# A change to a kernel

A Trainium2 kernel in raw Bass. Each change is traced through the code before it is run; then its result is given, and at the end why.

## The inputs

From the reference program:

~~~python
kernel_name = 'mk_adj_preln_d2_adj_r2_8d4df4'
~~~

The reference program's inputs, by name, type and shape:

~~~text
x: float32 [64, 128, 128]
adj: int32 [64, 128, 128]
nodemask: float32 [64, 128]
L0_gnn_W_fwd: float32 [128, 128]
L0_gnn_W_bwd: float32 [128, 128]
L0_gnn_W_loop: float32 [128, 128]
L0_gnn_Wg_fwd: float32 [128, 128]
L0_gnn_Wg_bwd: float32 [128, 128]
L0_gnn_Wg_loop: float32 [128, 128]
L0_gnn_b_fwd: float32 [39, 128]
L0_gnn_b_bwd: float32 [39, 128]
L0_gnn_b_loop: float32 [1, 128]
L0_gnn_bg_fwd: float32 [39, 128]
L0_gnn_bg_bwd: float32 [39, 128]
L0_gnn_bg_loop: float32 [1, 128]
L1_gnn_W_w: float32 [128, 128]
L1_gnn_W_b: float32 [128]
L1_gnn_Q_w: float32 [128, 128]
L1_gnn_Q_b: float32 [128]
L1_gnn_K_w: float32 [128, 128]
L1_gnn_K_b: float32 [128]
~~~

## The kernel

This version passes the check below. Parts that the changes do not touch are left out, as marked.

~~~python
from contextlib import ExitStack
import concourse.bass as bass
from concourse import mybir
F32 = mybir.dt.float32
BF16 = mybir.dt.bfloat16
I32 = mybir.dt.int32
ALU = mybir.AluOpType
ACT = mybir.ActivationFunctionType
AX = mybir.AxisListType
B, N, D = 64, 128, 128
PER = 4
GROUPS = B // PER
W = PER * D
RING = 4
RELS = 39
EPS = 1e-5
SLOPE = 0.2
SCALE = 1.0 / float(D) ** 0.5
MASKED = -(2.0 ** 100)
SPREAD = 32
PLAIN_SUM = 0.25 * W
CONSTANTS = 7
NAMES = (
    "stats0 rstd0 xn0 h0_turned h0T hg tanh vals onehot agg x1 stats1 rstd1 xn1 h1_turned h1T v vT hw hwS "
    "masked scores logits p p_turned pT pv rinv att y counted bn0 bn1 var_eps0 var_eps1 steep extra att_half y_half"
).split()
DMA_NAMES = ("x_in", "adj_in", "y_out")
OPEN = {"p_turned": 1, "pv": 1, "scores": 1, "p": 2, "att": 2, "pT": 1, "rinv": 1, "logits": 1, "y": 2, "y_out": 16}
def semaphores(sem, tag):
    S = {name: sem(f"{tag}_{name}") for name in NAMES}
    return S | {name: [sem(f"{tag}_{name}{r}") for r in range(RING)] for name in DMA_NAMES}
def start_counts(engine, S, *names):
    for name in names:
        for sem in S[name] if name in DMA_NAMES else [S[name]]:
            engine.sem_inc(sem, OPEN[name])
def wait(engine, S, name, value, at=None):
    if isinstance(value, int) and value <= 0:
        return
    engine.wait_ge(S[name] if at is None else S[name][at], value + OPEN.get(name, 0))
def apart(engine, j, passed):
    if not isinstance(j, int):
        engine.sem_inc(passed, 1)
def lin(j, c, per=1, plus=0):
    if isinstance(j, int):
        return per * (4 * j + c) + plus
    k = per * c + plus
    return j * (4 * per) + k if k else j * (4 * per)
def dma_round(j, c):
    r = c // RING + 1
    if isinstance(j, int):
        return 16 * (j + r)
    return j * 16 + 16 * r
def has(j, c):
    return not isinstance(j, int) or 0 <= c < GROUPS
def is_last(j, g):
    return isinstance(j, int) and g == GROUPS - 1
def ends(j, c, after):
    return isinstance(j, int) and c == GROUPS - 1 + after
def slots(engine, run, earliest, latest, first=None):
    full = -earliest
    loops = (GROUPS - latest - full) // RING
    for c in range(-latest if first is None else first, full):
        run(0, c)
    with engine.Fori(0, loops, 1) as j:
        for u in range(RING):
            run(j, full + u)
    for c in range(full + RING * loops, GROUPS - earliest):
        run(0, c)
def build(nc, t, out):
# ... lines 70 to 72 left out
    with ExitStack() as ctx:
        def sb(name, shape, dt=F32):
            return ctx.enter_context(nc.sbuf_tensor(name, shape, dt))
        def bank(name, cols=512):
            return ctx.enter_context(nc.psum_tensor(name, [128, cols], F32))
        def sem(name):
            return ctx.enter_context(nc.semaphore(name))
        pool_of_tiles = sb("pool_of_tiles", [128, 20 * W])
        tiles = iter(range(20))
        def ring(count):
            return [pool_of_tiles[:, k * W:(k + 1) * W] for k in (next(tiles) for _ in range(count))]
        x = ring(RING)
        adj = [sb(f"adj{r}", [128, W], I32) for r in range(RING)]
        x1 = ring(RING)
        y = ring(RING)
        two = range(2)
        xn0 = ring(2)
        xn1 = ring(2)
        h0T = ring(2)
        h1T = ring(2)
        th = [sb(f"th{r}", [128, W]) for r in two]
        vals = [sb(f"vals{r}", [128, W]) for r in two]
        onehot = [sb(f"onehot{r}", [128, W]) for r in two]
        masked = [sb(f"masked{r}", [128, W], BF16) for r in two]
        vT = [sb(f"vT{r}", [128, W]) for r in two]
        hW = [sb(f"hW{r}", [128, PER, D + 1]) for r in two]
        steep = sb("steep", [128, W])
        logits = [sb(f"logits{r}", [128, W]) for r in two]
# ... lines 101 to 103 left out
        rinv = [sb(f"rinv{r}", [128, PER]) for r in two]
        pT = [sb(f"pT{r}", [128, W]) for r in two]
        att = [sb(f"att{r}", [128, W]) for r in two]
        bn = [sb(f"bn{k}", [128, PER, 6]) for k in two]
        mv = [sb(f"mv{k}", [128, PER, 2]) for k in two]
        var_eps = [sb(f"var_eps{k}", [128, PER]) for k in two]
        rstd = [sb(f"rstd{k}", [128, PER]) for k in two]
        counted = sb("counted", [128, GROUPS])
        counted_out = sb("counted_out", [128, W], BF16)
        ident = sb("ident", [128, 128])
        masker = sb("masker", [128, 128], BF16)
        spread = sb("spread", [128, 128], BF16)
        unused = sb("unused", [128, PER])
        minus_half = sb("minus_half", [128, PER])
        W_loop, Wg_loop, Q_w, K_w = (sb(n, [128, 128]) for n in ("W_loop", "Wg_loop", "Q_w", "K_w"))
        W_wb = sb("W_wb", [128, D + 1])
        qk_b = sb("qk_b", [128, 2])
        WgT, QwT, KwT = (sb(n, [128, 128]) for n in ("WgT", "QwT", "KwT"))
        A = sb("A", [128, 128])
        C = sb("C", [128, 128])
# ... lines 124 to 126 left out
        w_hw = sb("w_hw", [128, D + 1])
        w_v = sb("w_v", [128, 128])
        v_bias = sb("v_bias", [128, 1])
        rows = sb("rows", [128, 3 * D + 1])
        rest = sb("rest", [128, 3 * D + 1])
        high = sb("high", [128, 3 * D + 1], BF16)
        middle = sb("middle", [128, 3 * D + 1], BF16)
        parts = sb("parts", [128, 3 * D + 1], BF16)
        over = sb("over", [128, GROUPS])
        over_row = sb("over_row", [128, 1])
        flag = sb("flag", [1, 1], I32)
# ... lines 138 to 142 left out
        extra = sb("extra", [128, B * D])
# ... lines 144 to 156 left out
        lifted = sb("lifted", [128, 2 * D])
        gvals = sb("gvals", [128, 2 * D])
        half_hot = sb("half_hot", [128, 2 * D])
        zeros = sb("zeros", [128, D], BF16)
        constants = sem("constants")
        passed = sem("passed")
        b_hg = bank("b_hg", 1024)
# ... lines 164 to 169 left out
        hg_view = b_hg[:, :].rearrange("p (b k) -> p b k", b=PER)
        def graph(tile, b):
            return tile[:, b * D:(b + 1) * D]
        def twice(row):
            return row.unsqueeze(1).to_broadcast([128, 2, row.shape[1]])
        def by_graph(tile):
            return tile[:, :].rearrange("p (b k) -> p b k", b=PER)
        def load_x(sp, S, j, c):
            r = c % RING
            wait(sp, S, "x1", lin(j, c, plus=-RING + 1))
            sp.dma_start(x[r][:, :].rearrange("p (b d) -> p b d", b=PER), x_dram[lin(j, c)]).then_inc(S["x_in"][r], 16)
        def load_adj(sp, S, j, c):
            r = c % RING
            wait(sp, S, "masked", lin(j, c, plus=-RING + 1))
            wait(sp, S, "counted", lin(j, c, plus=-RING + 1))
            sp.dma_start(adj[r][:, :].rearrange("p (b d) -> p b d", b=PER), adj_dram[lin(j, c)])\
              .then_inc(S["adj_in"][r], 16)
        def sync_store(sp, S, j, c):
            r = c % RING
            wait(sp, S, "y", lin(j, c, plus=1))
            sp.dma_start(out_dram[lin(j, c)], y[r][:, :].rearrange("p (b d) -> p b d", b=PER)).then_inc(S["y_out"][r], 16)
# ... lines 191 to 197 left out
        def sync_program(sp, S, weights=False):
# ... lines 199 to 221 left out
            for r in range(RING):
                stores = GROUPS // RING + (1 if r == (GROUPS - 1) % RING else 0)
                wait(sp, S, "y_out", 16 * stores, r)
        def mask(pool, S, j, g):
            if has(j, g):
                r = g % 2
                wait(pool, S, "scores", lin(j, g, plus=-1))
                apart(pool, j, passed)
                pool.tensor_scalar(masked[r][:, :], adj[g % RING][:, :], 0.0, None, ALU.is_equal)\
                    .then_inc(S["masked"], 1)
        def one_hot(pool, S, j, g):
            if has(j, g):
                r = g % 2
                pool.wait_ge(S["adj_in"][g % RING], dma_round(j, g))
                wait(pool, S, "agg", lin(j, g, plus=-1))
                apart(pool, j, passed)
                pool.tensor_scalar(onehot[r][:, :], adj[g % RING][:, :], 1.0, None, ALU.is_equal)\
                    .then_inc(S["onehot"], 1)
        def add_attention(pool, S, j, g):
            if has(j, g):
                r = g % RING
                wait(pool, S, "att", lin(j, g, plus=1))
                wait(pool, S, "y_out", dma_round(j, g - RING), r)
                pool.tensor_tensor(y[r][:, :], att[g % 2][:, :], x1[r][:, :], ALU.add).then_inc(S["y"], 1)
        def inverse_deviation(pool, S, j, g, k):
            if has(j, g):
                pool.wait_ge(S[f"stats{k}"], lin(j, g, plus=1))
                apart(pool, j, passed)
                pool.tensor_scalar(var_eps[k][:, :], mv[k][:, :, 1], EPS, None, ALU.add)\
                    .then_inc(S[f"var_eps{k}"], 1)
                pool.wait_ge(S[f"var_eps{k}"], lin(j, g, plus=1))
                pool.tensor_tensor(rstd[k][:, :], var_eps[k][:, :], minus_half[:, :], ALU.pow)\
                    .then_inc(S[f"rstd{k}"], 1)
        def pool_slot(pool, S, j, c):
            mask(pool, S, j, c)
            one_hot(pool, S, j, c + 1)
            inverse_deviation(pool, S, j, c + 2, 0)
            inverse_deviation(pool, S, j, c, 1)
            if not is_last(j, c - 3):
                add_attention(pool, S, j, c - 3)
        def pool_program(pool, S):
            start_counts(pool, S, "y")
            slots(pool, lambda j, c: pool_slot(pool, S, j, c), -3, 2)
        def relu_first(act, S, j, g):
            if has(j, g):
                r = g % 2
                act.wait_ge(S["h0_turned"], lin(j, g, plus=1))
                wait(act, S, "hg", lin(j, g, plus=-1))
                nc.scalar.activation(h0T[r][:, :], b_v[:, :], ACT.Relu).then_inc(S["h0T"], 1)
        def relu_second(act, S, j, g):
            if has(j, g):
                r = g % 2
                act.wait_ge(S["h1_turned"], lin(j, g, plus=1))
                wait(act, S, "scores", lin(j, g, plus=-1))
                nc.scalar.activation(h1T[r][:, :], b_h1[:, :], ACT.Relu).then_inc(S["h1T"], 1)
        def sum_bank(j, g):
            return b_v if is_last(j, g) else b_pv
        def attention(act, S, j, g):
            if has(j, g):
                r = g % 2
                wait(act, S, "pv", lin(j, g, plus=1))
                wait(act, S, "rinv", lin(j, g, plus=1))
                wait(act, S, "y", lin(j, g, plus=-1))
                for b in range(PER):
                    ins = nc.scalar.activation(graph(att[r], b), graph(sum_bank(j, g), b), ACT.Relu,
                                               scale=rinv[r][:, b:b + 1])
                    if is_last(j, g) and b % 2 == 1:
                        ins.then_inc(S["att_half"], 1)
                if not is_last(j, g):
                    ins.then_inc(S["att"], 1)
        def v_to_sbuf(act, S, j, g):
            if has(j, g):
                r = g % 2
                act.wait_ge(S["v"], lin(j, g, plus=1))
                wait(act, S, "scores", lin(j, g, plus=-1))
                nc.scalar.activation(vT[r][:, :], b_v[:, :], ACT.Identity, bias=v_bias[:, 0:1]).then_inc(S["vT"], 1)
        def count_plain(act, S, j, g):
            if has(j, g):
                act.wait_ge(S["adj_in"][g % RING], dma_round(j, g))
                wait(act, S, "counted", lin(j, g))
                col = lin(j, g)
                at = counted[:, col:col + 1] if isinstance(col, int) else counted[:, bass.ds(col, 1)]
                nc.scalar.activation(counted_out[:, :], adj[g % RING][:, :], ACT.Square, bias=minus_half[:, 0:1],
                                     accum_out=at).then_inc(S["counted"], 1)
        def hw_to_sbuf(act, S, j, g):
            if has(j, g):
                r = g % 2
                act.wait_ge(S["hw"], lin(j, g, plus=1))
                wait(act, S, "pv", lin(j, g, plus=-1))
                wait(act, S, "logits", lin(j, g, PER, -PER))
                nc.scalar.activation(hW[r][:, :, :], hg_view[:, :, 0:D + 1], ACT.Copy).then_inc(S["hwS"], 1)
        def pT_to_sbuf(act, S, j, g):
            if has(j, g):
                r = g % 2
                wait(act, S, "p_turned", lin(j, g, plus=1))
                wait(act, S, "pv", lin(j, g, plus=-1))
                nc.scalar.activation(pT[r][:, :], b_pT[:, :], ACT.Copy).then_inc(S["pT"], 1)
        def exponentials(act, S, j, g):
            if has(j, g):
                r = g % 2
                wait(act, S, "p_turned", lin(j, g, plus=-1))
                wait(act, S, "rinv", lin(j, g, plus=-1))
                for b in range(PER):
                    wait(act, S, "logits", lin(j, g, PER, b + 1))
                    ins = nc.scalar.activation(graph(p[r], b), graph(logits[r], b), ACT.Exp,
                                               bias=neg_max[r][:, b:b + 1], scale=-1.0, accum_out=p_sum[r][:, b:b + 1])
                ins.then_inc(S["p"], 1)
        def gate_tanh(act, S, j, g):
            if has(j, g):
                r = g % 2
                act.wait_ge(S["hg"], lin(j, g, plus=1))
                wait(act, S, "vals", lin(j, g, plus=-1))
                nc.scalar.activation(by_graph(th[r]), hg_view[:, :, D:2 * D], ACT.Tanh, scale=0.5).then_inc(S["tanh"], 1)
        def scalar_slot(act, S, j, c):
            if ends(j, c, 1):
                attention(act, S, j, c - 3)
                relu_second(act, S, j, c - 1)
                exponentials(act, S, j, c - 2)
                v_to_sbuf(act, S, j, c - 1)
                hw_to_sbuf(act, S, j, c - 1)
                pT_to_sbuf(act, S, j, c - 2)
                count_plain(act, S, j, c - 1)
                exponentials(act, S, j, c - 1)
                return
            if ends(j, c, 2):
                pT_to_sbuf(act, S, j, c - 2)
                attention(act, S, j, c - 3)
                return
            relu_first(act, S, j, c + 1)
            relu_second(act, S, j, c - 1)
            attention(act, S, j, c - 3)
            v_to_sbuf(act, S, j, c - 1)
            count_plain(act, S, j, c - 1)
            hw_to_sbuf(act, S, j, c - 1)
            pT_to_sbuf(act, S, j, c - 2)
            if not ends(j, c, 0):
                exponentials(act, S, j, c - 1)
            gate_tanh(act, S, j, c + 1)
        def norm_stats(dve, S, j, g, tile, k):
            for b in range(PER):
                ins = nc.vector.bn_stats(bn[k][:, b, :], graph(tile, b))
            ins.then_inc(S[f"bn{k}"], 1)
            dve.wait_ge(S[f"bn{k}"], lin(j, g, plus=1))
            apart(dve, j, passed)
            for b in range(PER):
                ins = nc.vector.bn_aggr(mv[k][:, b, :], bn[k][:, b, :])
            ins.then_inc(S[f"stats{k}"], 1)
        def norm_apply(tile_out, tile, k):
            for b in range(PER):
                ins = nc.vector.tensor_scalar(graph(tile_out, b), graph(tile, b), mv[k][:, b, 0:1],
                                              rstd[k][:, b:b + 1], ALU.subtract, ALU.mult)
            return ins
        def first_norm_stats(dve, S, j, g):
            if has(j, g):
                dve.wait_ge(S["x_in"][g % RING], dma_round(j, g))
                norm_stats(dve, S, j, g, x[g % RING], 0)
        def first_norm(dve, S, j, g):
            if has(j, g):
                dve.wait_ge(S["rstd0"], lin(j, g, plus=1))
                wait(dve, S, "h0_turned", lin(j, g, plus=-1))
                norm_apply(xn0[g % 2], x[g % RING], 0).then_inc(S["xn0"], 1)
        def second_norm(dve, S, j, g):
            if has(j, g):
                dve.wait_ge(S["rstd1"], lin(j, g, plus=1))
                wait(dve, S, "h1_turned", lin(j, g, plus=-1))
                norm_apply(xn1[g % 2], x1[g % RING], 1).then_inc(S["xn1"], 1)
        def scores_to_logits(dve, S, j, g):
            if has(j, g):
                r = g % 2
                wait(dve, S, "p", lin(j, g, plus=-1))
                dve.wait_ge(S["hwS"], lin(j, g, plus=1))
                wait(dve, S, "scores", lin(j, g, plus=1))
                for b in range(PER + 1):
                    if b < PER:
                        nc.vector.tensor_scalar(graph(steep, b), graph(b_e, b), SLOPE - 1.0, hW[r][:, b, D:D + 1],
                                                ALU.mult, ALU.max).then_inc(S["steep"], 1)
                    if b >= 1:
                        dve.wait_ge(S["steep"], lin(j, g, PER, b))
                        apart(dve, j, passed)
                        nc.vector.tensor_tensor_reduce(graph(logits[r], b - 1), graph(b_e, b - 1), graph(steep, b - 1),
                                                       -1.0, 3.0e38, ALU.add, ALU.min,
                                                       neg_max[r][:, b - 1:b]).then_inc(S["logits"], 1)
        def gated_values(dve, S, j, g):
            if has(j, g):
                r = g % 2
                dve.wait_ge(S["tanh"], lin(j, g, plus=1))
                wait(dve, S, "agg", lin(j, g, plus=-1))
                nc.vector.scalar_tensor_tensor(by_graph(vals[r]), by_graph(th[r]), 1.0, hg_view[:, :, 0:D],
                                               ALU.add, ALU.mult).then_inc(S["vals"], 1)
        def residual(dve, S, j, g, extra=None):
            if has(j, g):
                r = g % RING
                dve.wait_ge(S["agg"], lin(j, g, plus=1))
                wait(dve, S, "y", lin(j, g, plus=-RING + 1))
                if extra is None:
                    nc.vector.scalar_tensor_tensor(x1[r][:, :], b_agg[:, :], 0.0, x[r][:, :], ALU.max, ALU.add)\
                        .then_inc(S["x1"], 1)
                else:
                    at = lin(j, g, W)
                    more = extra[:, at:at + W] if isinstance(at, int) else extra[:, bass.ds(at, W)]
                    nc.vector.tensor_tensor(steep[:, :], b_agg[:, :], more, ALU.add).then_inc(S["extra"], 1)
                    dve.wait_ge(S["extra"], lin(j, g, plus=1))
                    nc.vector.scalar_tensor_tensor(x1[r][:, :], steep[:, :], 0.0, x[r][:, :], ALU.max, ALU.add)\
                        .then_inc(S["x1"], 1)
        def invert_sums(dve, S, j, g):
            if has(j, g):
                r = g % 2
                wait(dve, S, "p", lin(j, g, plus=1))
                wait(dve, S, "att", lin(j, g, plus=-1))
                nc.vector.reciprocal(rinv[r][:, :], p_sum[r][:, :]).then_inc(S["rinv"], 1)
        def second_norm_stats(dve, S, j, g):
            if has(j, g):
                r = g % RING
                dve.wait_ge(S["x1"], lin(j, g, plus=1))
                norm_stats(dve, S, j, g, x1[r], 1)
        def add_last_attention(dve, S):
            g = GROUPS - 1
            r = g % RING
            wait(dve, S, "y_out", dma_round(0, g - RING), r)
            for half in range(2):
                dve.wait_ge(S["att_half"], half + 1)
                s = slice(half * W // 2, (half + 1) * W // 2)
                nc.vector.tensor_tensor(y[r][:, s], att[g % 2][:, s], x1[r][:, s], ALU.add).then_inc(S["y_half"], 1)
        def vector_slot(dve, S, j, c, extra=None):
            if ends(j, c, 1):
                second_norm(dve, S, j, c - 1)
                scores_to_logits(dve, S, j, c - 2)
            else:
                scores_to_logits(dve, S, j, c - 2)
                second_norm(dve, S, j, c - 1)
            gated_values(dve, S, j, c)
            first_norm_stats(dve, S, j, c + 2)
            residual(dve, S, j, c, extra)
            invert_sums(dve, S, j, c - 2)
            second_norm_stats(dve, S, j, c)
            first_norm(dve, S, j, c + 2)
            if ends(j, c, 2):
                add_last_attention(dve, S)
        def turn(bank_, tile):
            for b in range(PER):
                ins = nc.tensor.transpose(graph(bank_, b), graph(tile, b), ident[:, :])
            return ins
        def keep_busy(products):
            for _ in range(products):
                nc.tensor.matmul(b_h1[:, :].rearrange("p (b k) -> p b k", b=PER), spread[:, :],
                                 spread[:, :].unsqueeze(1).to_broadcast([128, PER, 128]), start=True, stop=True)
        def gates_products(pe, S, j, g):
            if has(j, g):
                r = g % 2
                pe.wait_ge(S["h0T"], lin(j, g, plus=1))
                wait(pe, S, "hwS", lin(j, g, plus=-1))
                for b in range(PER):
                    if b % 2 == 0:
                        nc.tensor.matmul(hg_view[:, b:b + 2, :], spread[:, :], twice(parts[:, 0:2 * D]),
                                         start=True, stop=False)
                    ins = nc.tensor.matmul(hg_view[:, b, :], graph(h0T[r], b), w_hg[:, :], start=False, stop=b % 2 == 1)
                ins.then_inc(S["hg"], 1)
        def turn_first_norm(pe, S, j, g):
            if has(j, g):
                pe.wait_ge(S["xn0"], lin(j, g, plus=1))
                wait(pe, S, "vT", lin(j, g, plus=-2))
                turn(b_v, xn0[g % 2]).then_inc(S["h0_turned"], 1)
# ... lines 484 to 508 left out
        def hw_product(pe, S, j, g):
            if has(j, g):
                r = g % 2
                pe.wait_ge(S["vals"], lin(j, g, plus=2) if not isinstance(j, int) else min(g + 2, GROUPS))
                for b in range(PER):
                    if b % 2 == 0:
                        nc.tensor.matmul(hg_view[:, b:b + 2, 0:D + 1], spread[:, :], twice(parts[:, 2 * D:3 * D + 1]),
                                         start=True, stop=False)
                    ins = nc.tensor.matmul(hg_view[:, b, 0:D + 1], graph(h1T[r], b), w_hw[:, :], start=False,
                                           stop=b % 2 == 1)
                ins.then_inc(S["hw"], 1)
        def scores_product(pe, S, j, g):
            if has(j, g):
                r = g % 2
                pe.wait_ge(S["masked"], lin(j, g, plus=1))
                wait(pe, S, "logits", lin(j, g, PER))
                pe.wait_ge(S["vT"], lin(j, g, plus=1))
                nc.tensor.matmul(b_e[:, :], masker[:, :], masked[r][:, :], start=True, stop=False)
                for b in range(PER):
                    ins = nc.tensor.matmul(graph(b_e, b), graph(vT[r], b), graph(h1T[r], b), start=False,
                                           stop=b == PER - 1)
                ins.then_inc(S["scores"], 1)
# ... lines 531 to 539 left out
        def tensor_slot(pe, S, j, c):
            if ends(j, c, 1):
                turn_second_norm(pe, S, j, c - 1)
                v_product(pe, S, j, c - 1)
                hw_product(pe, S, j, c - 1)
                turn_p(pe, S, j, c - 2)
                scores_product(pe, S, j, c - 1)
                weighted_sum(pe, S, j, c - 2)
                keep_busy(6)
                return
            turn_second_norm(pe, S, j, c - 1)
            turn_p(pe, S, j, c - 2)
            if ends(j, c, 2):
                keep_busy(4)
            relational_sum(pe, S, j, c)
            v_product(pe, S, j, c - 1)
            hw_product(pe, S, j, c - 1)
            scores_product(pe, S, j, c - 1)
            gates_products(pe, S, j, c + 1)
            turn_first_norm(pe, S, j, c + 2)
            weighted_sum(pe, S, j, c - 2)
        main = semaphores(sem, "m")
# ... lines 562 to 567 left out
        scores_folded = sem("scores_folded")
        folded = sem("folded")
        flagged = sem("flagged")
# ... lines 571 to 577 left out
        def load_biases(sp):
            sp.dma_start(W_wb[:, D:D + 1], t["L1_gnn_W_b"].unsqueeze(1)).then_inc(scores_in, 16)
            sp.dma_start(qk_b[:, 0:1], t["L1_gnn_Q_b"].unsqueeze(1)).then_inc(scores_in, 16)
            sp.dma_start(qk_b[:, 1:2], t["L1_gnn_K_b"].unsqueeze(1)).then_inc(scores_in, 16)
        block = nc.Block()
        with block:
            @block.sync
            def _(sp):
                sync_program(sp, main, True)
            @block.gpsimd
            def _(pool):
                pool.memset(ident[:, :], 0.0).then_inc(constants, 1)
                pool.memset(masker[:, :], 0.0).then_inc(constants, 1)
                pool.memset(spread[:, :], 1.0 / SPREAD).then_inc(constants, 1)
                pool.memset(minus_half[:, :], -0.5).then_inc(constants, 1)
                pool.memset(parts[:, :], 0.0).then_inc(constants, 1)
                pool.wait_ge(constants, 2)
                for m, fill in ((ident, 1.0), (masker, MASKED)):
                    pool.affine_select(out=m[:, :], in_=m[:, :], compare_op=ALU.not_equal, fill=fill, base=0,
                                       pattern=[[-1, 128]], channel_multiplier=1).then_inc(constants, 1)
                pool.wait_ge(constants, CONSTANTS)
                pool_program(pool, main)
            @block.scalar
            def _(act):
# ... lines 602 to 611 left out
                nc.scalar.activation(w_hg[:, D:2 * D], b_agg[:, 0:D], ACT.Copy).then_inc(gates_folded, 1)
                start_counts(act, main, "p", "att", "pT")
                relu_first(act, main, 0, 0)
                gate_tanh(act, main, 0, 0)
                act.wait_ge(turned, 4)
                nc.scalar.activation(A[:, :], b_pv[:, 0:D], ACT.Copy)
                nc.scalar.activation(C[:, :], b_pv[:, 2 * D:3 * D], ACT.Copy)
# ... lines 619 to 627 left out
                nc.scalar.activation(w_hw[:, D:D + 1], b_pv[:, D + 1:D + 2], ACT.Copy,
                                     scale=SCALE * (1.0 - SLOPE)).then_inc(scores_folded, 1)
                gate_tanh(act, main, 0, 1)
                s = slice(3 * D, 3 * D + 1)
                act.wait_ge(scores_folded, 3)
                nc.scalar.activation(high[:, s], rows[:, s], ACT.Copy).then_inc(scores_folded, 1)
                act.wait_ge(scores_folded, 4)
                nc.scalar.activation(rest[:, s], high[:, s], ACT.Identity, bias=rows[:, s], scale=-1.0)\
                    .then_inc(scores_folded, 1)
                act.wait_ge(scores_folded, 5)
                nc.scalar.activation(middle[:, s], rest[:, s], ACT.Copy).then_inc(scores_folded, 1)
                act.wait_ge(constants, CONSTANTS)
                act.wait_ge(scores_folded, 6)
                nc.scalar.activation(parts[0:32, s], high[0:32, s], ACT.Copy)
                nc.scalar.activation(parts[32:64, s], middle[32:64, s], ACT.Copy)
                nc.scalar.activation(parts[64:96, s], middle[64:96, s], ACT.Identity, bias=rest[64:96, s],
                                     scale=-1.0).then_inc(scores_folded, 1)
                slots(act, lambda j, c: scalar_slot(act, main, j, c), -3, 1, first=1)
            @block.vector
            def _(dve):
                start_counts(dve, main, "rinv", "logits")
                first_norm_stats(dve, main, 0, 0)
                s = slice(0, 3 * D)
                dve.wait_ge(rows_in, 48)
                nc.vector.tensor_scalar(rows[:, 0:D], rows[:, 0:D], 0.5, None, ALU.mult).then_inc(folded, 1)
                dve.wait_ge(folded, 1)
                nc.vector.tensor_copy(high[:, s], rows[:, s]).then_inc(folded, 1)
                dve.wait_ge(folded, 2)
                nc.vector.tensor_tensor(rest[:, s], rows[:, s], high[:, s], ALU.subtract).then_inc(folded, 1)
                dve.wait_ge(folded, 3)
                nc.vector.tensor_copy(middle[:, s], rest[:, s]).then_inc(folded, 1)
                first_norm(dve, main, 0, 0)
                dve.wait_ge(constants, CONSTANTS)
                dve.wait_ge(folded, 4)
                nc.vector.tensor_copy(parts[0:32, s], high[0:32, s])
                nc.vector.tensor_copy(parts[32:64, s], middle[32:64, s])
                nc.vector.tensor_tensor(parts[64:96, s], rest[64:96, s], middle[64:96, s], ALU.subtract)\
                    .then_inc(folded, 1)
                first_norm_stats(dve, main, 0, 1)
                dve.wait_ge(turned, 3)
                nc.vector.tensor_copy(w_hw[:, 0:D], b_pv[:, 0:D])
                nc.vector.tensor_copy(QwT[:, :], b_pv[:, D:2 * D])
                nc.vector.tensor_copy(KwT[:, :], b_pv[:, 2 * D:3 * D]).then_inc(folded, 1)
                first_norm(dve, main, 0, 1)
                def run(j, c):
                    vector_slot(dve, main, j, c)
                    if ends(j, c, 2):
                        dve.wait_ge(main["counted"], GROUPS)
                        nc.vector.tensor_scalar(over[:, :], counted[:, :], PLAIN_SUM + 1.0, None, ALU.is_gt)\
                            .then_inc(flagged, 1)
                        dve.wait_ge(flagged, 1)
                        nc.vector.tensor_reduce(over_row[:, :], over[:, :], AX.X, ALU.max).then_inc(flagged, 1)
                slots(dve, run, -2, 2, first=0)
                dve.wait_ge(flag_turned, 1)
                nc.vector.tensor_reduce(flag[:, :], b_agg[0:1, 0:128], AX.X, ALU.max).then_inc(flagged, 1)
            @block.tensor
            def _(pe):
# ... lines 685 to 715 left out
                                 start=True, stop=True).then_inc(turned, 1)
                gates_products(pe, main, 0, 1)
                turn_first_norm(pe, main, 0, 2)
                pe.wait_ge(scores_folded, 7)
                slots(pe, lambda j, c: tensor_slot(pe, main, j, c), -2, 2, first=1)
                pe.wait_ge(flagged, 2)
                pe.wait_ge(main["x1"], GROUPS)
                nc.tensor.transpose(b_agg[0:1, 0:128], over_row[:, :], ident[:, :]).then_inc(flag_turned, 1)
        again = semaphores(sem, "a")
# ... lines 725 to 750 left out
        def relation_loads(sp, i):
            sp.dma_start(gx[:, :], t["x"][i]).then_inc(gx_in, 16)
            sp.dma_start(gadj[:, :], t["adj"][i]).then_inc(gadj_in, 16)
# ... lines 754 to 774 left out
        def scalar_again(act):
            with act.Fori(0, B, 1) as i:
                with act.Fori(0, RELS, 1) as r:
                    act.wait_ge(r_gate_in, i * RELS + r + 1)
                    nc.scalar.activation(gate[:, :], gate_in[:, :], ACT.Tanh, scale=0.5).then_inc(r_gate, 1)
            start_counts(act, again, "p", "att", "pT")
            slots(act, lambda j, c: scalar_slot(act, again, j, c), -3, 1)
        def vector_again(dve):
            nc.vector.memset(zeros[:, :], 0.0).then_inc(rel_folded, 1)
            dve.wait_ge(rel_turned, 1)
# ... lines 785 to 857 left out
            def _(sp):
                on_flag(sp, sync_again)
            @block.gpsimd
            def _(pool):
                on_flag(pool, pool_again)
            @block.scalar
            def _(act):
                on_flag(act, scalar_again)
            @block.vector
            def _(dve):
                on_flag(dve, vector_again)
            @block.tensor
            def _(pe):
                on_flag(pe, tensor_again)
_INS = ['x', 'adj', 'L0_gnn_W_fwd', 'L0_gnn_W_bwd', 'L0_gnn_W_loop', 'L0_gnn_Wg_fwd', 'L0_gnn_Wg_bwd',
        'L0_gnn_Wg_loop', 'L0_gnn_b_fwd', 'L0_gnn_b_bwd', 'L0_gnn_b_loop', 'L0_gnn_bg_fwd', 'L0_gnn_bg_bwd',
        'L0_gnn_bg_loop', 'L1_gnn_W_w', 'L1_gnn_W_b', 'L1_gnn_Q_w', 'L1_gnn_Q_b', 'L1_gnn_K_w', 'L1_gnn_K_b']
def kernel(**inputs):
# ... lines 876 to 881 left out
    for name in _INS:
        arrays[f"in_{name}"] = _np.ascontiguousarray(inputs[name])
        a = arrays[f"in_{name}"]
        aps[name] = nc.dram_tensor(f"in_{name}", a.shape, _mybir.dt.from_np(a.dtype), kind="ExternalInput").ap()
    out = nc.dram_tensor("out", (B, N, D), F32, kind="ExternalOutput").ap()
# ... lines 887 to 890 left out
~~~

## The check

Each version is built for the chip and then run in the instruction-level simulator with its race detector on. The run must end, and the outputs must be finite and agree with the reference within bounds. A version can fail by a data race, a semaphore race, a deadlock, NaN or inf, wrong values, a read of memory that it has not written, or a refusal by the build. The simulator fills memory that was never written with NaN and refuses most reads of bytes that still belong to an earlier tile. The race detector takes semaphore waits and drains, with what follows from them, as order. Queue order serves between TensorE's matmuls and transposes, except in the row-tile case below; on another engine it does not order a compute instruction's write after an earlier compute instruction's read, whatever the distance. It also counts as data races, when nothing orders them, two engines on one PSUM bank and 32-partition quadrant, reads included; two matmuls from different row tiles of one tiling mode into one bank and quadrant; and two Pool instructions in which different Q7 cores both read or both write the same 16 partitions, the cores being counted from each operand's start partition. A wait on an engine's compute instruction covers its earlier compute instructions. Most reads of SBUF or PSUM bytes last written under another tensor's name are refused, padding included.

## Change 1, to the kernel above

~~~diff
--- before.py
+++ after.py
@@ -18,11 +18,11 @@
 SCALE = 1.0 / float(D) ** 0.5
 MASKED = -(2.0 ** 100)
 SPREAD = 32
-PLAIN_SUM = 0.25 * W
-CONSTANTS = 7
+PLAIN_SUM = 1.0 * W
+CONSTANTS = 8
 NAMES = (
     "stats0 rstd0 xn0 h0_turned h0T hg tanh vals onehot agg x1 stats1 rstd1 xn1 h1_turned h1T v vT hw hwS "
-    "masked scores logits p p_turned pT pv rinv att y counted bn0 bn1 var_eps0 var_eps1 steep extra att_half y_half"
+    "masked scores logits p p_turned pT pv rinv att y bn0 bn1 neg_mean0 neg_mean1 off_one off_zero var_eps0 var_eps1 steep extra att_half y_half"
 ).split()
 DMA_NAMES = ("x_in", "adj_in", "y_out")
 OPEN = {"p_turned": 1, "pv": 1, "scores": 1, "p": 2, "att": 2, "pT": 1, "rinv": 1, "logits": 1, "y": 2, "y_out": 16}
@@ -107,14 +107,16 @@
         bn = [sb(f"bn{k}", [128, PER, 6]) for k in two]
         mv = [sb(f"mv{k}", [128, PER, 2]) for k in two]
         var_eps = [sb(f"var_eps{k}", [128, PER]) for k in two]
+        neg_mean = [sb(f"neg_mean{k}", [128, PER]) for k in two]
         rstd = [sb(f"rstd{k}", [128, PER]) for k in two]
+        squares = sb("squares", [128, 2, GROUPS])
         counted = sb("counted", [128, GROUPS])
-        counted_out = sb("counted_out", [128, W], BF16)
         ident = sb("ident", [128, 128])
         masker = sb("masker", [128, 128], BF16)
         spread = sb("spread", [128, 128], BF16)
         unused = sb("unused", [128, PER])
         minus_half = sb("minus_half", [128, PER])
+        minus_one = sb("minus_one", [128, 1])
         W_loop, Wg_loop, Q_w, K_w = (sb(n, [128, 128]) for n in ("W_loop", "Wg_loop", "Q_w", "K_w"))
         W_wb = sb("W_wb", [128, D + 1])
         qk_b = sb("qk_b", [128, 2])
@@ -128,10 +130,10 @@
         w_v = sb("w_v", [128, 128])
         v_bias = sb("v_bias", [128, 1])
         rows = sb("rows", [128, 3 * D + 1])
-        rest = sb("rest", [128, 3 * D + 1])
-        high = sb("high", [128, 3 * D + 1], BF16)
-        middle = sb("middle", [128, 3 * D + 1], BF16)
-        parts = sb("parts", [128, 3 * D + 1], BF16)
+        rest = sb("rest", [128, 2 * D])
+        high = sb("high", [128, 2 * D], BF16)
+        middle = sb("middle", [128, 2 * D], BF16)
+        parts = sb("parts", [128, 2 * D], BF16)
         over = sb("over", [128, GROUPS])
         over_row = sb("over_row", [128, 1])
         flag = sb("flag", [1, 1], I32)
@@ -157,6 +159,8 @@
         lifted = sb("lifted", [128, 2 * D])
         gvals = sb("gvals", [128, 2 * D])
         half_hot = sb("half_hot", [128, 2 * D])
+        off_one = sb("off_one", [128, W])
+        off_zero = sb("off_zero", [128, W])
         zeros = sb("zeros", [128, D], BF16)
         constants = sem("constants")
         passed = sem("passed")
@@ -181,7 +185,7 @@
         def load_adj(sp, S, j, c):
             r = c % RING
             wait(sp, S, "masked", lin(j, c, plus=-RING + 1))
-            wait(sp, S, "counted", lin(j, c, plus=-RING + 1))
+            wait(sp, S, "onehot", lin(j, c, plus=-RING + 1))
             sp.dma_start(adj[r][:, :].rearrange("p (b d) -> p b d", b=PER), adj_dram[lin(j, c)])\
               .then_inc(S["adj_in"][r], 16)
         def sync_store(sp, S, j, c):
@@ -222,43 +226,37 @@
             for r in range(RING):
                 stores = GROUPS // RING + (1 if r == (GROUPS - 1) % RING else 0)
                 wait(sp, S, "y_out", 16 * stores, r)
-        def mask(pool, S, j, g):
-            if has(j, g):
-                r = g % 2
-                wait(pool, S, "scores", lin(j, g, plus=-1))
-                apart(pool, j, passed)
-                pool.tensor_scalar(masked[r][:, :], adj[g % RING][:, :], 0.0, None, ALU.is_equal)\
-                    .then_inc(S["masked"], 1)
-        def one_hot(pool, S, j, g):
-            if has(j, g):
-                r = g % 2
-                pool.wait_ge(S["adj_in"][g % RING], dma_round(j, g))
-                wait(pool, S, "agg", lin(j, g, plus=-1))
-                apart(pool, j, passed)
-                pool.tensor_scalar(onehot[r][:, :], adj[g % RING][:, :], 1.0, None, ALU.is_equal)\
-                    .then_inc(S["onehot"], 1)
         def add_attention(pool, S, j, g):
             if has(j, g):
                 r = g % RING
                 wait(pool, S, "att", lin(j, g, plus=1))
                 wait(pool, S, "y_out", dma_round(j, g - RING), r)
                 pool.tensor_tensor(y[r][:, :], att[g % 2][:, :], x1[r][:, :], ALU.add).then_inc(S["y"], 1)
-        def inverse_deviation(pool, S, j, g, k):
-            if has(j, g):
+        def normalize(pool, S, j, g, k, tile, out):
+            if has(j, g):
+                turned_name = f"h{k}_turned"
                 pool.wait_ge(S[f"stats{k}"], lin(j, g, plus=1))
                 apart(pool, j, passed)
-                pool.tensor_scalar(var_eps[k][:, :], mv[k][:, :, 1], EPS, None, ALU.add)\
+                pool.tensor_scalar(var_eps[k][:, :], mv[k][:, :, 1], EPS, 1.0, ALU.add, ALU.mult)\
                     .then_inc(S[f"var_eps{k}"], 1)
+                pool.tensor_scalar(neg_mean[k][:, :], mv[k][:, :, 0], -1.0, 0.0, ALU.mult, ALU.add)\
+                    .then_inc(S[f"neg_mean{k}"], 1)
                 pool.wait_ge(S[f"var_eps{k}"], lin(j, g, plus=1))
                 pool.tensor_tensor(rstd[k][:, :], var_eps[k][:, :], minus_half[:, :], ALU.pow)\
                     .then_inc(S[f"rstd{k}"], 1)
+                wait(pool, S, turned_name, lin(j, g, plus=-1))
+                pool.wait_ge(S[f"neg_mean{k}"], lin(j, g, plus=1))
+                pool.wait_ge(S[f"rstd{k}"], lin(j, g, plus=1))
+                apart(pool, j, passed)
+                for b in range(PER):
+                    ins = pool.tensor_scalar(graph(out[g % 2], b), graph(tile[g % RING], b), neg_mean[k][:, b:b + 1],
+                                             rstd[k][:, b:b + 1], ALU.add, ALU.mult)
+                ins.then_inc(S[f"xn{k}"], 1)
         def pool_slot(pool, S, j, c):
-            mask(pool, S, j, c)
-            one_hot(pool, S, j, c + 1)
-            inverse_deviation(pool, S, j, c + 2, 0)
-            inverse_deviation(pool, S, j, c, 1)
+            normalize(pool, S, j, c + 2, 0, x, xn0)
             if not is_last(j, c - 3):
                 add_attention(pool, S, j, c - 3)
+            normalize(pool, S, j, c, 1, x1, xn1)
         def pool_program(pool, S):
             start_counts(pool, S, "y")
             slots(pool, lambda j, c: pool_slot(pool, S, j, c), -3, 2)
@@ -295,21 +293,34 @@
                 act.wait_ge(S["v"], lin(j, g, plus=1))
                 wait(act, S, "scores", lin(j, g, plus=-1))
                 nc.scalar.activation(vT[r][:, :], b_v[:, :], ACT.Identity, bias=v_bias[:, 0:1]).then_inc(S["vT"], 1)
-        def count_plain(act, S, j, g):
+        def sum_at(way, j, g):
+            col = lin(j, g)
+            return squares[:, way, col:col + 1] if isinstance(col, int) else squares[:, way, bass.ds(col, 1)]
+        def one_hot(act, S, j, g, exact=False):
             if has(j, g):
                 act.wait_ge(S["adj_in"][g % RING], dma_round(j, g))
-                wait(act, S, "counted", lin(j, g))
-                col = lin(j, g)
-                at = counted[:, col:col + 1] if isinstance(col, int) else counted[:, bass.ds(col, 1)]
-                nc.scalar.activation(counted_out[:, :], adj[g % RING][:, :], ACT.Square, bias=minus_half[:, 0:1],
-                                     accum_out=at).then_inc(S["counted"], 1)
-        def hw_to_sbuf(act, S, j, g):
-            if has(j, g):
-                r = g % 2
-                act.wait_ge(S["hw"], lin(j, g, plus=1))
-                wait(act, S, "pv", lin(j, g, plus=-1))
-                wait(act, S, "logits", lin(j, g, PER, -PER))
-                nc.scalar.activation(hW[r][:, :, :], hg_view[:, :, 0:D + 1], ACT.Copy).then_inc(S["hwS"], 1)
+                wait(act, S, "agg", lin(j, g, plus=-1))
+                if exact:
+                    nc.scalar.activation(off_one[:, :], adj[g % RING][:, :], ACT.Square, bias=minus_one[:, 0:1])\
+                        .then_inc(S["off_one"], 1)
+                    act.wait_ge(S["off_one"], lin(j, g, plus=1))
+                    nc.scalar.activation(onehot[g % 2][:, :], off_one[:, :], ACT.Relu, scale=-1.0, bias=1.0)\
+                        .then_inc(S["onehot"], 1)
+                else:
+                    nc.scalar.activation(onehot[g % 2][:, :], adj[g % RING][:, :], ACT.Square,
+                                         accum_out=sum_at(0, j, g)).then_inc(S["onehot"], 1)
+        def mask(act, S, j, g, exact=False):
+            if has(j, g):
+                act.wait_ge(S["adj_in"][g % RING], dma_round(j, g))
+                wait(act, S, "scores", lin(j, g, plus=-1))
+                if exact:
+                    nc.scalar.activation(off_zero[:, :], adj[g % RING][:, :], ACT.Square).then_inc(S["off_zero"], 1)
+                    act.wait_ge(S["off_zero"], lin(j, g, plus=1))
+                    nc.scalar.activation(masked[g % 2][:, :], off_zero[:, :], ACT.Relu, scale=-1.0, bias=1.0)\
+                        .then_inc(S["masked"], 1)
+                else:
+                    nc.scalar.activation(masked[g % 2][:, :], adj[g % RING][:, :], ACT.Square, bias=minus_one[:, 0:1],
+                                         accum_out=sum_at(1, j, g)).then_inc(S["masked"], 1)
         def pT_to_sbuf(act, S, j, g):
             if has(j, g):
                 r = g % 2
@@ -332,15 +343,13 @@
                 act.wait_ge(S["hg"], lin(j, g, plus=1))
                 wait(act, S, "vals", lin(j, g, plus=-1))
                 nc.scalar.activation(by_graph(th[r]), hg_view[:, :, D:2 * D], ACT.Tanh, scale=0.5).then_inc(S["tanh"], 1)
-        def scalar_slot(act, S, j, c):
+        def scalar_slot(act, S, j, c, exact=False):
             if ends(j, c, 1):
                 attention(act, S, j, c - 3)
                 relu_second(act, S, j, c - 1)
                 exponentials(act, S, j, c - 2)
                 v_to_sbuf(act, S, j, c - 1)
-                hw_to_sbuf(act, S, j, c - 1)
                 pT_to_sbuf(act, S, j, c - 2)
-                count_plain(act, S, j, c - 1)
                 exponentials(act, S, j, c - 1)
                 return
             if ends(j, c, 2):
@@ -351,13 +360,14 @@
             relu_second(act, S, j, c - 1)
             attention(act, S, j, c - 3)
             v_to_sbuf(act, S, j, c - 1)
-            count_plain(act, S, j, c - 1)
-            hw_to_sbuf(act, S, j, c - 1)
+            mask(act, S, j, c, exact)
             pT_to_sbuf(act, S, j, c - 2)
+            one_hot(act, S, j, c + 1, exact)
             if not ends(j, c, 0):
                 exponentials(act, S, j, c - 1)
             gate_tanh(act, S, j, c + 1)
         def norm_stats(dve, S, j, g, tile, k):
+            wait(dve, S, f"xn{k}", lin(j, g))
             for b in range(PER):
                 ins = nc.vector.bn_stats(bn[k][:, b, :], graph(tile, b))
             ins.then_inc(S[f"bn{k}"], 1)
@@ -366,25 +376,10 @@
             for b in range(PER):
                 ins = nc.vector.bn_aggr(mv[k][:, b, :], bn[k][:, b, :])
             ins.then_inc(S[f"stats{k}"], 1)
-        def norm_apply(tile_out, tile, k):
-            for b in range(PER):
-                ins = nc.vector.tensor_scalar(graph(tile_out, b), graph(tile, b), mv[k][:, b, 0:1],
-                                              rstd[k][:, b:b + 1], ALU.subtract, ALU.mult)
-            return ins
         def first_norm_stats(dve, S, j, g):
             if has(j, g):
                 dve.wait_ge(S["x_in"][g % RING], dma_round(j, g))
                 norm_stats(dve, S, j, g, x[g % RING], 0)
-        def first_norm(dve, S, j, g):
-            if has(j, g):
-                dve.wait_ge(S["rstd0"], lin(j, g, plus=1))
-                wait(dve, S, "h0_turned", lin(j, g, plus=-1))
-                norm_apply(xn0[g % 2], x[g % RING], 0).then_inc(S["xn0"], 1)
-        def second_norm(dve, S, j, g):
-            if has(j, g):
-                dve.wait_ge(S["rstd1"], lin(j, g, plus=1))
-                wait(dve, S, "h1_turned", lin(j, g, plus=-1))
-                norm_apply(xn1[g % 2], x1[g % RING], 1).then_inc(S["xn1"], 1)
         def scores_to_logits(dve, S, j, g):
             if has(j, g):
                 r = g % 2
@@ -401,6 +396,14 @@
                         nc.vector.tensor_tensor_reduce(graph(logits[r], b - 1), graph(b_e, b - 1), graph(steep, b - 1),
                                                        -1.0, 3.0e38, ALU.add, ALU.min,
                                                        neg_max[r][:, b - 1:b]).then_inc(S["logits"], 1)
+        def hw_to_sbuf(dve, S, j, g):
+            if has(j, g):
+                r = g % 2
+                dve.wait_ge(S["hw"], lin(j, g, plus=1))
+                wait(dve, S, "pv", lin(j, g, plus=-1))
+                nc.vector.tensor_tensor(hW[r][:, :, :], hg_view[:, :, 0:D + 1],
+                                        rows[:, 2 * D:3 * D + 1].unsqueeze(1).to_broadcast([128, PER, D + 1]), ALU.add)\
+                    .then_inc(S["hwS"], 1)
         def gated_values(dve, S, j, g):
             if has(j, g):
                 r = g % 2
@@ -443,18 +446,13 @@
                 s = slice(half * W // 2, (half + 1) * W // 2)
                 nc.vector.tensor_tensor(y[r][:, s], att[g % 2][:, s], x1[r][:, s], ALU.add).then_inc(S["y_half"], 1)
         def vector_slot(dve, S, j, c, extra=None):
-            if ends(j, c, 1):
-                second_norm(dve, S, j, c - 1)
-                scores_to_logits(dve, S, j, c - 2)
-            else:
-                scores_to_logits(dve, S, j, c - 2)
-                second_norm(dve, S, j, c - 1)
+            scores_to_logits(dve, S, j, c - 2)
             gated_values(dve, S, j, c)
             first_norm_stats(dve, S, j, c + 2)
             residual(dve, S, j, c, extra)
             invert_sums(dve, S, j, c - 2)
             second_norm_stats(dve, S, j, c)
-            first_norm(dve, S, j, c + 2)
+            hw_to_sbuf(dve, S, j, c - 1)
             if ends(j, c, 2):
                 add_last_attention(dve, S)
         def turn(bank_, tile):
@@ -510,12 +508,9 @@
             if has(j, g):
                 r = g % 2
                 pe.wait_ge(S["vals"], lin(j, g, plus=2) if not isinstance(j, int) else min(g + 2, GROUPS))
+                wait(pe, S, "hwS", lin(j, g))
                 for b in range(PER):
-                    if b % 2 == 0:
-                        nc.tensor.matmul(hg_view[:, b:b + 2, 0:D + 1], spread[:, :], twice(parts[:, 2 * D:3 * D + 1]),
-                                         start=True, stop=False)
-                    ins = nc.tensor.matmul(hg_view[:, b, 0:D + 1], graph(h1T[r], b), w_hw[:, :], start=False,
-                                           stop=b % 2 == 1)
+                    ins = nc.tensor.matmul(hg_view[:, b, 0:D + 1], graph(h1T[r], b), w_hw[:, :], start=True, stop=True)
                 ins.then_inc(S["hw"], 1)
         def scores_product(pe, S, j, g):
             if has(j, g):
@@ -591,6 +586,7 @@
                 pool.memset(spread[:, :], 1.0 / SPREAD).then_inc(constants, 1)
                 pool.memset(minus_half[:, :], -0.5).then_inc(constants, 1)
                 pool.memset(parts[:, :], 0.0).then_inc(constants, 1)
+                pool.memset(minus_one[:, :], -1.0).then_inc(constants, 1)
                 pool.wait_ge(constants, 2)
                 for m, fill in ((ident, 1.0), (masker, MASKED)):
                     pool.affine_select(out=m[:, :], in_=m[:, :], compare_op=ALU.not_equal, fill=fill, base=0,
@@ -612,6 +608,7 @@
                 nc.scalar.activation(w_hg[:, D:2 * D], b_agg[:, 0:D], ACT.Copy).then_inc(gates_folded, 1)
                 start_counts(act, main, "p", "att", "pT")
                 relu_first(act, main, 0, 0)
+                one_hot(act, main, 0, 0)
                 gate_tanh(act, main, 0, 0)
                 act.wait_ge(turned, 4)
                 nc.scalar.activation(A[:, :], b_pv[:, 0:D], ACT.Copy)
@@ -628,26 +625,15 @@
                 nc.scalar.activation(w_hw[:, D:D + 1], b_pv[:, D + 1:D + 2], ACT.Copy,
                                      scale=SCALE * (1.0 - SLOPE)).then_inc(scores_folded, 1)
                 gate_tanh(act, main, 0, 1)
-                s = slice(3 * D, 3 * D + 1)
-                act.wait_ge(scores_folded, 3)
-                nc.scalar.activation(high[:, s], rows[:, s], ACT.Copy).then_inc(scores_folded, 1)
-                act.wait_ge(scores_folded, 4)
-                nc.scalar.activation(rest[:, s], high[:, s], ACT.Identity, bias=rows[:, s], scale=-1.0)\
-                    .then_inc(scores_folded, 1)
-                act.wait_ge(scores_folded, 5)
-                nc.scalar.activation(middle[:, s], rest[:, s], ACT.Copy).then_inc(scores_folded, 1)
                 act.wait_ge(constants, CONSTANTS)
-                act.wait_ge(scores_folded, 6)
-                nc.scalar.activation(parts[0:32, s], high[0:32, s], ACT.Copy)
-                nc.scalar.activation(parts[32:64, s], middle[32:64, s], ACT.Copy)
-                nc.scalar.activation(parts[64:96, s], middle[64:96, s], ACT.Identity, bias=rest[64:96, s],
-                                     scale=-1.0).then_inc(scores_folded, 1)
+                mask(act, main, 0, 0)
+                one_hot(act, main, 0, 1)
                 slots(act, lambda j, c: scalar_slot(act, main, j, c), -3, 1, first=1)
             @block.vector
             def _(dve):
                 start_counts(dve, main, "rinv", "logits")
                 first_norm_stats(dve, main, 0, 0)
-                s = slice(0, 3 * D)
+                s = slice(0, 2 * D)
                 dve.wait_ge(rows_in, 48)
                 nc.vector.tensor_scalar(rows[:, 0:D], rows[:, 0:D], 0.5, None, ALU.mult).then_inc(folded, 1)
                 dve.wait_ge(folded, 1)
@@ -656,7 +642,6 @@
                 nc.vector.tensor_tensor(rest[:, s], rows[:, s], high[:, s], ALU.subtract).then_inc(folded, 1)
                 dve.wait_ge(folded, 3)
                 nc.vector.tensor_copy(middle[:, s], rest[:, s]).then_inc(folded, 1)
-                first_norm(dve, main, 0, 0)
                 dve.wait_ge(constants, CONSTANTS)
                 dve.wait_ge(folded, 4)
                 nc.vector.tensor_copy(parts[0:32, s], high[0:32, s])
@@ -668,14 +653,17 @@
                 nc.vector.tensor_copy(w_hw[:, 0:D], b_pv[:, 0:D])
                 nc.vector.tensor_copy(QwT[:, :], b_pv[:, D:2 * D])
                 nc.vector.tensor_copy(KwT[:, :], b_pv[:, 2 * D:3 * D]).then_inc(folded, 1)
-                first_norm(dve, main, 0, 1)
                 def run(j, c):
                     vector_slot(dve, main, j, c)
                     if ends(j, c, 2):
-                        dve.wait_ge(main["counted"], GROUPS)
+                        dve.wait_ge(main["onehot"], GROUPS)
+                        dve.wait_ge(main["masked"], GROUPS)
+                        nc.vector.tensor_tensor(counted[:, :], squares[:, 0, :], squares[:, 1, :], ALU.add)\
+                            .then_inc(flagged, 1)
+                        dve.wait_ge(flagged, 1)
                         nc.vector.tensor_scalar(over[:, :], counted[:, :], PLAIN_SUM + 1.0, None, ALU.is_gt)\
                             .then_inc(flagged, 1)
-                        dve.wait_ge(flagged, 1)
+                        dve.wait_ge(flagged, 2)
                         nc.vector.tensor_reduce(over_row[:, :], over[:, :], AX.X, ALU.max).then_inc(flagged, 1)
                 slots(dve, run, -2, 2, first=0)
                 dve.wait_ge(flag_turned, 1)
@@ -716,9 +704,9 @@
                                  start=True, stop=True).then_inc(turned, 1)
                 gates_products(pe, main, 0, 1)
                 turn_first_norm(pe, main, 0, 2)
-                pe.wait_ge(scores_folded, 7)
+                pe.wait_ge(scores_folded, 3)
                 slots(pe, lambda j, c: tensor_slot(pe, main, j, c), -2, 2, first=1)
-                pe.wait_ge(flagged, 2)
+                pe.wait_ge(flagged, 3)
                 pe.wait_ge(main["x1"], GROUPS)
                 nc.tensor.transpose(b_agg[0:1, 0:128], over_row[:, :], ident[:, :]).then_inc(flag_turned, 1)
         again = semaphores(sem, "a")
@@ -778,7 +766,7 @@
                     act.wait_ge(r_gate_in, i * RELS + r + 1)
                     nc.scalar.activation(gate[:, :], gate_in[:, :], ACT.Tanh, scale=0.5).then_inc(r_gate, 1)
             start_counts(act, again, "p", "att", "pT")
-            slots(act, lambda j, c: scalar_slot(act, again, j, c), -3, 1)
+            slots(act, lambda j, c: scalar_slot(act, again, j, c, exact=True), -3, 1)
         def vector_again(dve):
             nc.vector.memset(zeros[:, :], 0.0).then_inc(rel_folded, 1)
             dve.wait_ge(rel_turned, 1)
~~~

### Trace

1. Hunks in order.
 - Constants: `PLAIN_SUM` becomes 512, `CONSTANTS` 8. Names: `counted` leaves; `neg_mean0/1`, `off_one`, `off_zero` enter.
 - SBUF: new `neg_mean`, `squares` [128,2,16], `minus_one`, `off_one`, `off_zero`; `counted_out` goes; `rest/high/middle/parts` shrink to 2D columns.
 - `load_adj` waits on `onehot` instead of `counted`.
 - Pool: `mask` and `one_hot` leave; `normalize` writes `xn0/xn1`.
 - Scalar: `one_hot` and `mask` as Square with sums, plus an exact form; `hw_to_sbuf` and `count_plain` leave.
 - Vector: norm application leaves; `norm_stats` waits on `xn{k}`; `hw_to_sbuf` arrives as an add with `rows`.
 - Tensor: `hw_product` loses its bias matmul; it waits on `hwS`.
 - Prologues, the `flagged` counts, the `scores_folded` wait (7 to 3), and the exact call in `scalar_again`.

2. Constants. Memsets: ident, masker, spread, minus_half, parts, minus_one are 6; two `affine_select` make 8, equal to `CONSTANTS`. `pool.wait_ge(constants, 2)` still follows all memsets and needs the first two, ident and masker. `minus_one` is first read in `mask(act, main, 0, 0)`, right after `act.wait_ge(constants, CONSTANTS)`.

3. Values of the fast masks. `onehot = adj^2`, `masked = (adj-1)^2`. For 0 and 1 these are the one-hot of 1 and the mask of 0. The sums add to 1 per element, 512 per row and group, below 513. A value 2 contributes 5, so a row with one has 516 and is flagged; -1 also gives 5. The exact form `relu(1-(adj-1)^2)` is right for any integer. Each `accum_out` has its own column; all 16 columns of each way are written before the sum, since Vector waits for `onehot` and `masked` at 16.

4. Scalar group coverage. Prologue: `one_hot` 0, `mask` 0, `one_hot` 1. Slots begin at c=1 with `mask(1)`, `one_hot(2)`; loop slots c=3..6 with j=0..2 reach group 15 as `one_hot(15)` in slot 14; `mask(15)` is in slot 15, which is not an early return. In the second pass slots start at -1: `one_hot(0)`, then `mask(0)` and `one_hot(1)`. No group is missed or done twice.

5. Reuse of `onehot` and `masked`. `one_hot(g)` waits `agg >= g-1`, so group g-2 has been used. `mask(g)` waits `scores` at g-1 plus opening 1, so scores g-2 is complete. `adj` reuse: both reads of group g-4 are complete at `masked` and `onehot >= g-3`.

6. Are the single buffers `off_one` and `off_zero` overwritten while Scalar still reads them? Slot c runs `mask(c)` before `one_hot(c+1)`. The wait `off_zero >= c+1` is on a Scalar instruction behind `one_hot(c)`, so it covers that read before `off_one` is rewritten. Symmetrically the wait on `off_one` in `one_hot(c)` covers the `off_zero` read of `mask(c-1)`. The two waits alternate and protect each other, from slot 0 on.

7. Pool `normalize`. `var_eps` is rewritten for g only after `rstd >= g` was waited on by Pool itself. `neg_mean` and `rstd` of g-1 are read by the four applications; Pool waits `stats{k} >= g+1`, and Vector produced that after `wait(dve, S, f"xn{k}", lin(j, g))`, so the applications of g-1 are done. The same wait protects `mv` and `bn` against Vector. `neg_mean` and `rstd` are both waited on before use. `xn[g%2]` waits `h{k}_turned >= g-1`. All operands are SBUF at partition 0, so each Q7 core keeps its own partitions.

8. Moved reads of `x` and `x1`. Pool's read of `x` follows `stats0`, which follows `x_in`. Reload of x waits `x1(g-4)`, which follows agg, vals, tanh, hg, h0T, h0_turned and so xn0. `residual(g)` waits `y >= g-3`; Pool issued `normalize(g-4,1)` in slot g-4 and the add of g-4 in slot g-1, so the wait covers it.

9. `hw_to_sbuf` on Vector. One input is PSUM, the other SBUF, which the Trainium skill allows (at most one tensor input from PSUM). Write of `hW[g%2]` against `steep` reads of g-2: the `logits` wait has gone. Vector queue order does not serve. `scores_to_logits(g-2)` in the slot before ran `dve.wait_ge(S["steep"], ...)` for b=1..4, so all four reads had completed. The matmul reads of g-2 are covered by the `pv` wait.

10. Bias value. Formerly spread (1/32) over three blocks of 32 partitions rebuilt the high, middle and low parts of `rows`; the plain add needs `rows` itself replicated. Columns 2D:3D come under `rows_in 48`. Column 3D is written in left-out lines, before the third `scores_folded`: the old code read it after that wait over all partitions. Vector reads it after `hw >= 1`, behind PE's `scores_folded >= 3`. Its replication past partition 95 is not printed.

11. PSUM `b_hg`. `hw_product(c-1)` waits `vals >= c+1`, so tanh(c) and vals(c) have left the bank. With `start=True` the Trainium skill says only the bits of the bank are cleared and own columns overwritten; nothing is accumulating. Vector's read follows `hw`; `gates_products(c+1)` waits `hwS >= c`, and tanh(c+1) follows that. No two engines meet there.

12. Can the new chain lock? Slot c: Vector logits(c-2) needs hwS from slot c-1 and scores from PE slot c-1. vals(c) needs tanh(c) from Scalar slot c-1. stats0(c+2) needs xn0(c+1), Pool slot c-1. agg(c) needs p(c-2) and onehot(c), both Scalar slot c-1. Then hw(c-1) needs vals(c), already issued before `hw_to_sbuf(c-1)`. Scalar tanh(c+1) needs hg(c+1), which needs that hwS; exponentials(c-1) before it need logits in Vector slot c+1, whose inputs are scores(c-1) and hwS(c-1). Pool's add(c-3) needs pv from PE slot c-1. No cycle appears.

13. Ends. First trip: Pool c=-2 normalizes group 0 after Vector's first stats; Vector's `first_norm_stats(1)` waits xn0 at 1. Last: PE slot 16 issues v(15), hw(15), turn_p(14), scores(15); Vector slot 16 does logits(14), invert(14), hW(15), slot 17 logits(15). exponentials(14) lie ahead of (15) on Scalar. The chain closes.

14. Narrowed tiles: `s = slice(0, 2 * D)` fits, gates read `parts[:, 0:2 * D]`, no printed reader goes further. `folded` still counts 6.

15. Flag counts. Sum 1, compare 2, reduce 3; PE waits 3. The final reduce into `flag` makes 4, formerly 3. A reader waiting on a literal 3 would now be too early; `on_flag` and parts of `sync_program` are left out, and no hunk touches such a wait. This stays open.

16. Forecast. Printed orders close. Riskiest new access is the Vector write of `hW`, closed by the `steep` waits. What remains is the unseen flag wait and the replicated column of `rows`. A pass is the more likely outcome.

Verdict before the run: it passes the check (chance of passing: 71 in 100).

### Result

The version passed the check. It also gave the right result on a Trainium2 chip.

## Why change 1 passed

A near version failed with a data race:

~~~text
PsumBankConflict: PSUM bank conflict (core 0): PE WRITE(b_hg) and the earlier DVE READ(b_hg) both use PSUM bank 0, partitions 0-31, and nothing orders them: the earlier instruction is DVE instruction #495 and engine PE is only synchronized with DVE instructions through #494.
Prior Instruction I-1447 : DVE TensorTensor wait:S[m_pv]>=14 out=[dt.float32@hW0_set:[[516, 128], [1, 516]]] in=[dt.float32@b_hg_set:[[1024, 128], [256, 4], [1, 129]], dt.float32@rows_set+256:[[385, 128], [0, 4], [1, 129]]] op=AluOpType.add  update:S[m_hwS]++1
[cut]
~~~

From that version to this one:

~~~diff
--- before.py
+++ after.py
@@ -509,4 +509,5 @@
                 r = g % 2
                 pe.wait_ge(S["vals"], lin(j, g, plus=2) if not isinstance(j, int) else min(g + 2, GROUPS))
+                wait(pe, S, "hwS", lin(j, g))
                 for b in range(PER):
                     ins = nc.tensor.matmul(hg_view[:, b, 0:D + 1], graph(h1T[r], b), w_hw[:, :], start=True, stop=True)
~~~

The closest place is the reuse of `b_hg` by the last `hw_product`. In ordinary slots `gates_products(c+1)` runs `wait(pe, S, "hwS", lin(j, g, plus=-1))`, so PE knows that `hw_to_sbuf(c-1)` has read the bank before the next `hw_product`. In slot 15 `gates_products(16)` fails `has`, so that wait is absent. `hw_product(15)` in slot 16 then waits only for `vals` at `min(g + 2, GROUPS)`, 16. Vector issues vals(15) in slot 15 before `hw_to_sbuf(14)`, so 16 does not cover that read.

The added `wait(pe, S, "hwS", lin(j, g))` demands 15 for g=15, which is `hw_to_sbuf(14)`. The near version lacks only this line. Its message names a DVE add with `S[m_pv]>=14` (13 plus the opening 1, so g=14, and `hW0`), against a PE write of `b_hg`. PE is ordered only through #494, likely the last `bn_aggr` of `second_norm_stats`(15). The PE instruction is likely the first matmul of `hw_product(15)`.

Before the change the copy was on Scalar, ahead of `relu_second`(15), whose `h1T` PE likely awaits in a left-out line.

The deciding rule, two engines on one bank and quadrant, is in the message and in the Trainium skill's PSUM page.

The trace in hindsight. The forecast was right. Step 11 decided the bank, but incompletely: "`gates_products(c+1)` waits `hwS >= c`" is true for groups up to 15, and no such product follows slot 14. It closed with "No two engines meet there" without using the new wait that step 1 had listed, so the tail case of hW(14) against hw(15) was not examined. Step 16 likewise named `hW` rather than `b_hg` as the riskiest access.



Steps 10 and 15 rested on left-out lines. The pass settles both for this check: the replicated `rows` column gives right values, and no unseen wait on `flagged` is met too early. The chip run also gave the right result.

To carry over. When the evacuation of a PSUM bank moves to another engine, check the next matmul into that bank in the last slots too, where a wait inside a guarded step no longer runs, and count whether the remaining wait covers a read issued after its producer.
